# A change to a kernel

A Trainium2 kernel in Tile. Each change is traced through the code before it is run; then its result is given, and at the end why.

## The inputs

From the reference program:

~~~python
kernel_name = 'mk_adaln_d1_jaxref_r8_a389e4'
~~~

The reference program's inputs, by name, type and shape:

~~~text
L0_attn_x: float32 [16, 512, 128]
L0_attn_wq: float32 [128, 128]
L0_attn_bq: float32 [128]
L0_attn_wk: float32 [128, 128]
L0_attn_bk: float32 [128]
L0_attn_wv: float32 [128, 128]
L0_attn_bv: float32 [128]
L0_attn_wo: float32 [128, 128]
L0_attn_bo: float32 [128]
L0_ffn_gate_w: float32 [8, 128]
L0_ffn_w1: float32 [8, 128, 128]
L0_ffn_w2: float32 [8, 128, 128]
L0_ffn_w3: float32 [8, 128, 128]
L0_ffn_w1s: float32 [1, 128, 128]
L0_ffn_w2s: float32 [1, 128, 128]
L0_ffn_w3s: float32 [1, 128, 128]
L0_c: float32 [16, 128]
L0_wmod: float32 [128, 768]
~~~

## The kernel

This version passes the check below.

~~~python
import math
from contextlib import ExitStack
import numpy as np
import concourse.bass as bass
import concourse.tile as tile
from concourse import mybir
from concourse._compat import with_exitstack
F32 = mybir.dt.float32
BF16 = mybir.dt.bfloat16
I32 = mybir.dt.int32
AF = mybir.ActivationFunctionType
ALU = mybir.AluOpType
AX = mybir.AxisListType
PSUM = bass.MemoryType.PSUM
DRAM = bass.MemoryType.DRAM
P = 128
B, S, D = 16, 512, 128
H, DH, WINDOW = 16, 8, 32
E = 8
NT = S // P
QB = 64
NB = S // QB
QM = 32
KM = QM + 2 * WINDOW
U = 128
NU = S // U
G, J = 4, 4
SP = S + 2 * WINDOW
EPS = 1e-5
SCALE = DH ** -0.5
NEG = -1e30
GROUPS = (3, 3, 3, 3, 2)
SORTED = sum(GROUPS)
MAX_T = 4 * max(GROUPS)
QUAD = 4
def quads_of(nb):
    return -(-(2 * nb * NT + E - 1) // QUAD)
MAX_R = QUAD * quads_of(max(GROUPS))
@with_exitstack
def adaln_block(ctx: ExitStack, tc: tile.TileContext, x, wq, bq, wk, bk, wv, bv, wo, bo,
                gate_w, w1, w2, w3, w1s, w2s, w3s, c, wmod, k_wide, k_onehot, out):
    nc = tc.nc
    const = ctx.enter_context(tc.tile_pool(name="const", bufs=1))
    dram = ctx.enter_context(tc.tile_pool(name="dram", bufs=1, space=DRAM))
    x_p = ctx.enter_context(tc.tile_pool(name="x", bufs=6))
    wk_p = ctx.enter_context(tc.tile_pool(name="wk", bufs=3))
    def mm(o, lhsT, rhs, start=True, stop=True):
        nc.tensor.matmul(o, lhsT, rhs, start=start, stop=stop)
    small = const.tile([27, D], F32, name="small")
    nc.scalar.dma_start(out=small[0:16, :], in_=c)
    setup = ctx.enter_context(tc.tile_pool(name="setup", bufs=1))
    wmod_sb = wk_p.tile([P, QUAD, 3 * D], F32, tag="wg", name="wmod_sb", bufs=3).rearrange("p k c -> p (k c)")[:, 0 : 6 * D]
    nc.scalar.dma_start(out=wmod_sb, in_=wmod)
    n_first = 140
    wide_1 = const.tile([P, n_first], F32, name="wide_1")
    nc.sync.dma_start(out=wide_1, in_=k_wide[:, 0:n_first])
    ident = wide_1[:, 0:128]
    rank = wide_1[:, 128:136]
    head_of_row = wide_1[:, 136:140]
    xs = {}
    def load_x(b):
        if b < B:
            xs[b] = x_p.tile([P, NT, D], F32, tag="x", name=f"x{b}")
            nc.sync.dma_start(out=xs[b], in_=x[b].rearrange("(t p) d -> p t d", p=P))
    load_x(0)
    w_in_all = wk_p.tile([P, QUAD, D], F32, tag="xg", name="w_in", bufs=3)
    w_in = [w_in_all[:, n, :] for n in range(4)]
    nc.scalar.dma_start(out=w_in[0], in_=wq)
    nc.sync.dma_start(out=w_in[1], in_=wk)
    for n, v in enumerate((bq, bk)):
        nc.scalar.dma_start(out=small[24 + n : 25 + n, :], in_=v.unsqueeze(0))
    nc.sync.dma_start(out=small[16:24, :], in_=gate_w)
    nc.sync.dma_start(
        out=small[26:27, :].rearrange("o (n g c) -> o n g c", n=2, g=G),
        in_=bv.unsqueeze(0).rearrange("o (g n c) -> o n g c", n=2, g=G),
    )
    nc.sync.dma_start(out=w_in[2], in_=wv)
    packed = const.tile([P, k_onehot.shape[1]], BF16, name="packed")
    nc.sync.dma_start(out=packed, in_=k_onehot)
    ident_bf = packed[:, 0:128]
    query_of = packed[:, 128:256]
    band_m = packed[:, 256 : 256 + 3 * 4 * KM].rearrange("p (v i k) -> p v i k", v=3, i=4)
    n0 = 256 + 12 * KM
    band_w = packed[:, n0 : n0 + 2 * P].rearrange("p (h k) -> p h k", h=2)
    n0 += 2 * P
    add_w = packed[:, n0 : n0 + 3 * P].rearrange("p (v k) -> p v k", v=3)
    n0 += 3 * P
    pieces_0 = packed[:, n0 : n0 + 512]
    n0 += 512
    before = packed[:, n0 : n0 + P]
    n0 += P
    ones = packed[:, n0 : n0 + P]
    n0 += P
    onehot = packed[0 : 3 * E, n0 : n0 + E * P].rearrange("p (e k) -> p e k", e=E)
    load_x(1)
    wide_2 = const.tile([P, k_wide.shape[1] - n_first], F32, name="wide_2")
    nc.sync.dma_start(out=wide_2, in_=k_wide[:, n_first:])
    upto = wide_2[:, 0:64].rearrange("p (e k) -> p e k", e=E)
    count = wide_2[:, 64:192]
    full = wide_2[:, 192:208]
    load_x(2)
    nc.sync.dma_start(out=w_in[3], in_=wo)
    bo_rows = setup.tile([B, D], F32, name="bo_rows")
    nc.sync.dma_start(out=bo_rows, in_=bo.unsqueeze(0).to_broadcast([B, D]))
    ws_sb = const.tile([P, 3, D], F32, name="ws_sb")
    w1s_sb, w3s_sb, w2s_sb = (ws_sb[:, n, :] for n in range(3))
    experts = dram.tile([E, P, 3 * D], F32, name="experts")
    apart = const.tile([1, 1], F32, name="apart")
    zero = const.tile([P, D], F32, name="zero")
    neg_half = const.tile([P, NT], F32, name="neg_half")
    NPC = 5
    pieces_of = [const.tile([P, 4, G, 32], BF16, name=f"pieces{n}") for n in range(NPC)]
    NVO = 3
    v_own_of = [const.tile([P, 2, 4 * 8 * 32 + 16], F32, name=f"v_own{n}") for n in range(NVO)]
    smallT = const.tile([P, 27], F32, name="smallT")
    modT = const.tile([P, 6, B], F32, name="modT")
    wT = [const.tile([P, D], F32, name=f"wT{n}") for n in range(4)]
    wqT, wkT, wvT, woT = wT
    gate_wT = smallT[:, 16:24]
    bq_c, bk_c = (smallT[:, 24 + n : 25 + n] for n in range(2))
    mod_rows = dram.tile([B, 5, D], F32, name="mod_rows")
    def mod(m, b):
        return modT[:, m, b : b + 1]
    def rows_of(b, m0, m1, t):
        nc.sync.dma_start(
            out=t, in_=mod_rows[b : b + 1, m0:m1, :].rearrange("b m d -> b (m d)").to_broadcast([P, (m1 - m0) * D])
        )
    first_of = [sum(GROUPS[:g]) for g in range(len(GROUPS))] + list(range(SORTED, B))
    group_of = [g for g, nb in enumerate((*GROUPS, *[1] * (B - SORTED))) for _ in range(nb)]
    scores = [const.tile([P, nb * NT, E], F32, name=f"scores{g}") for g, nb in enumerate(GROUPS)]
    scores += [const.tile([P, NT, E], F32, name=f"scores_all{b}") for b in range(SORTED, B)]
    table = [dram.tile([MAX_R * P, D], F32, name=f"table{n}") for n in range(2)]
    result = [dram.tile([quads_of(nb) * QUAD * P, D], F32, name=f"result{g}") for g, nb in enumerate(GROUPS)]
    with ExitStack() as c1:
        act = c1.enter_context(tc.tile_pool(name="act", bufs=2))
        tiny = c1.enter_context(tc.tile_pool(name="tiny", bufs=4))
        ps_s = c1.enter_context(tc.tile_pool(name="ps_s", bufs=3, space=PSUM))
        ps_m = c1.enter_context(tc.tile_pool(name="ps_m", bufs=2, space=PSUM))
        def misc(name):
            return ps_m.tile([P, 512], F32, tag="m", name=name)
        def moments(b, name):
            stats = tiny.tile([P, NT, 6], F32, tag="stats", name=f"stats_{name}")
            mv = tiny.tile([P, NT, 2], F32, tag="mv", name=f"mv_{name}")
            for t in range(NT):
                nc.vector.bn_stats(stats[:, t, :], xs[b][:, t, :])
            for t in range(NT):
                nc.vector.bn_aggr(mv[:, t, :], stats[:, t, :])
            veps = tiny.tile([P, NT], F32, tag="veps", name=f"veps_{name}")
            rstd = tiny.tile([P, NT], F32, tag="rstd", name=f"rstd_{name}")
            shift = tiny.tile([P, NT], F32, tag="shift", name=f"shift_{name}")
            nc.gpsimd.tensor_scalar_add(veps, mv[:, :, 1], EPS)
            nc.gpsimd.tensor_tensor(rstd, veps, neg_half, ALU.pow)
            nc.gpsimd.tensor_scalar_mul(shift, mv[:, :, 0], -1.0)
            nc.gpsimd.tensor_tensor(shift, shift, rstd, ALU.mult)
            return rstd, shift
        def normalized(b, name, rstd, shift):
            xn = wk_p.tile([P, NT, D], F32, tag="xn", name=f"xn_{name}", bufs=1)
            for t in range(NT):
                nc.scalar.activation(
                    xn[:, t, :], xs[b][:, t, :], AF.Identity, bias=shift[:, t : t + 1], scale=rstd[:, t : t + 1]
                )
            return xn
        def transposed_to(ps, src):
            for t in range(NT):
                nc.tensor.transpose(ps[:, t * P : (t + 1) * P], src[:, t, :], ident)
        def padded(tag, b):
            t = act.tile([P, SP], F32, tag=tag, name=f"{tag}_{b}")
            nc.gpsimd.memset(t[:, 0:WINDOW], 0.0)
            nc.gpsimd.memset(t[:, SP - WINDOW : SP], 0.0)
            return t
        def turned_once(n, w):
            ps = misc(f"w_{n}")
            nc.tensor.transpose(ps[:, 0:D], w, ident)
            nc.vector.tensor_copy(wT[n], ps[:, 0:D])
        def modulated(m0, m1):
            ps = misc(f"mod_{m0}")
            for m in range(m0, m1):
                mm(ps[:, (m - m0) * B : (m - m0 + 1) * B], wmod_sb[:, m * D : (m + 1) * D], smallT[:, 0:B])
            nc.vector.tensor_copy(modT[:, m0:m1, :].rearrange("p m b -> p (m b)"), ps[:, 0 : (m1 - m0) * B])
        def before_first():
            half = setup.tile([B, D], F32, name="half")
            nc.scalar.activation(half, small[0:16, :], AF.Tanh, scale=0.5)
            turned_once(0, w_in[0])
            turned_once(1, w_in[1])
            nc.vector.scalar_tensor_tensor(half, half, 1.0, small[0:16, :], ALU.add, ALU.mult)
            nc.vector.tensor_scalar_mul(small[0:16, :], half, 0.5)
            ps = misc("small")
            nc.tensor.transpose(ps[:, 0:27], small, ident[0:27, 0:27])
            nc.vector.tensor_copy(smallT, ps[:, 0:27])
            modulated(0, 2)
            nc.vector.tensor_scalar_add(modT[:, 1, :], modT[:, 1, :], 1.0)
            turned_once(2, w_in[2])
        def zero_but_ones(t):
            nc.gpsimd.memset(t, 0.0)
            nc.gpsimd.memset(
                t[:, :, 0 : 4 * 8 * 32].rearrange("p s (m c) -> p s m c", c=32)[:, :, :, DH : DH + 1], 1.0
            )
        def operands():
            for t in v_own_of[:2]:
                zero_but_ones(t)
            for t in pieces_of[:2]:
                nc.gpsimd.tensor_copy(t.rearrange("p i g r -> p (i g r)"), pieces_0)
        def more_operands():
            for t in pieces_of[2:]:
                nc.gpsimd.tensor_copy(t.rearrange("p i g r -> p (i g r)"), pieces_0)
            zero_but_ones(v_own_of[2])
            nc.gpsimd.memset(zero, 0.0)
        def gate(t, shape, name):
            mag = setup.tile(shape, F32, name=f"mag_{name}")
            nc.vector.scalar_tensor_tensor(mag, t, -1.0, t, ALU.mult, ALU.max)
            nc.vector.tensor_scalar_max(mag, mag, 0.25)
            sign = setup.tile(shape, F32, name=f"sign_{name}")
            nc.vector.tensor_scalar(sign, t, 0.0, 2.0, ALU.is_ge, ALU.mult)
            nc.vector.scalar_tensor_tensor(t, sign, -1.0, mag, ALU.add, ALU.mult)
        def before_second():
            for n, w in enumerate((w1s, w3s, w2s)):
                nc.sync.dma_start(out=ws_sb[:, n, :], in_=w[0])
            ps = misc("rows")
            mm(ps[0:B, :], smallT[:, 0:B], wmod_sb[:, 2 * D : 6 * D])
            rows = wk_p.tile([P, QUAD, 3 * D], F32, tag="wg", name="setup_rows", bufs=3).rearrange("p k c -> p (k c)")[0:B, 0 : 5 * D]
            rows = rows.rearrange("b (m d) -> b m d", d=D)
            nc.vector.tensor_copy(rows[:, 0, :], ps[0:B, 0:D])
            nc.vector.tensor_copy(rows[:, 2:5, :].rearrange("p m d -> p (m d)"), ps[0:B, D : 4 * D])
            nc.vector.tensor_scalar_add(rows[:, 3, :], rows[:, 3, :], 1.0)
            for m in (0, 4):
                gate(rows[:, m, :], [B, D], f"rows{m}")
            yield
            wo_pairs = wk_p.tile([P, QUAD, D], F32, tag="xg", name="wo_pairs", bufs=3)[:, 0, :]
            nc.vector.tensor_copy(
                wo_pairs.rearrange("p (n g c) -> p n g c", n=2, g=G),
                w_in[3].rearrange("p (g n c) -> p n g c", n=2, g=G),
            )
            turned_once(3, wo_pairs)
            bv_c = setup.tile([P, B], F32, name="bv_c")
            nc.vector.tensor_copy(bv_c, smallT[:, 26:27].to_broadcast([P, B]))
            ps = misc("bo")
            mm(ps[0:B, 0:D], bv_c, wT[3])
            nc.vector.tensor_tensor(rows[:, 1, :], ps[0:B, 0:D], bo_rows, ALU.add)
            nc.vector.tensor_tensor(rows[:, 1, :], rows[:, 1, :], rows[:, 0, :], ALU.mult)
            nc.sync.dma_start(out=mod_rows[:, :, :], in_=rows)
            yield
            modulated(5, 6)
            gate(modT[:, 5, :], [P, B], "cols")
        def experts_and_zeros():
            for n, w in enumerate((w1, w3, w2)):
                nc.sync.dma_start(out=experts[:, :, n * D : (n + 1) * D], in_=w)
                yield
            for t in table:
                for n in range(0, MAX_R, 8):
                    nc.sync.dma_start(
                        out=t.rearrange("(r p) d -> p r d", p=P)[:, n : n + 8, :],
                        in_=zero.unsqueeze(1).to_broadcast([P, 8, D]),
                    )
                    yield
        class Batch:
            pass
        def project(b):
            m = made[b] = Batch()
            stat = moments(b, f"a{b}")
            yield
            xn = normalized(b, f"a{b}", *stat)
            yield
            m.hT = hT = padded("hT", b)
            ps = misc(f"xnT_{b}")
            transposed_to(ps, xn)
            nc.scalar.activation(hT[:, WINDOW : WINDOW + S], ps, AF.Identity, bias=mod(0, b), scale=mod(1, b))
            yield
            ps = misc(f"q_{b}")
            mm(ps, wqT, hT[:, WINDOW : WINDOW + S])
            qT = wk_p.tile([P, S], F32, tag="qT", name=f"qT_{b}", bufs=1)
            nc.scalar.activation(qT, ps, AF.Identity, bias=bq_c)
            m.q_own = act.tile([P, S // QM, J, QM], F32, tag="q_own", name=f"q_own_{b}")
            def separate(j):
                scaled = nc.vector.tensor_scalar_mul if b == 0 and j % 2 else nc.scalar.mul
                scaled(m.q_own[:, :, j, :], qT.rearrange("p (i q) -> p i q", q=QM), head_of_row[:, j : j + 1])
            yield
            separate(0)
            separate(1)
            yield
            ps = misc(f"k_{b}")
            mm(ps, wkT, hT[:, WINDOW : WINDOW + S])
            m.kT = kT = padded("kT", b)
            nc.scalar.activation(kT[:, WINDOW : WINDOW + S], ps, AF.Identity, bias=bk_c)
            separate(2)
            separate(3)
        def project_v(b):
            m = made[b]
            hT = m.hT
            m.v_own = []
            for half in range(2):
                ps = misc(f"v_{b}_{half}")
                for n in range(4):
                    i = half * 4 + n
                    mm(ps[:, n * D : (n + 1) * D], hT[:, i * QB : i * QB + P], wvT)
                t = v_own_of[(2 * b + half) % NVO]
                nc.scalar.copy(
                    t[:, :, 0 : 4 * 8 * 32].rearrange("p s (m c) -> p m s c", c=32)[:, :, :, 0:DH],
                    ps.rearrange("p (m s c) -> p m s c", s=2, c=DH),
                )
                m.v_own += [(t.rearrange("p s c -> p (s c)"), 8 * n) for n in range(4)]
                yield
        def edge(u):
            return 0 if u == 0 else 2 if u == NU - 1 else 1
        spare = []
        def score_banks(name):
            t = [ps_s.tile([P, 2, 512], F32, tag="s", name=f"{name}_{n}") for n in range(2)]
            return t, [t[g // 2][:, g % 2, :] for g in range(G)]
        def row_max(b, u, kT, q_own):
            neg = tiny.tile([P, 4, G], F32, tag="neg", name=f"neg_{b}_{u}")
            tiles, bank = score_banks(f"s_{b}_{u}")
            spare.append(tiles[1])
            for g in range(G):
                r = slice(32 * g, 32 * g + 32)
                mm(bank[g][:, 0 : 4 * KM], query_of[r], band_m[r, edge(u)].rearrange("p i k -> p (i k)"),
                   stop=False)
            for i in range(4):
                n = 4 * u + i
                for g in range(G):
                    r = slice(32 * g, 32 * g + 32)
                    mm(bank[g][:, i * KM : (i + 1) * KM], q_own[r, n].rearrange("p j q -> p (j q)"),
                       kT[r, n * QM : n * QM + KM], start=False, stop=i == 3)
            for n in range(2):
                nc.vector.tensor_reduce(
                    neg[:, :, 2 * n : 2 * n + 2].rearrange("p i g -> p g i"),
                    tiles[n][:, :, 0 : 4 * KM].rearrange("p g (i k) -> p g i k", i=4),
                    AX.X, ALU.max, negate=True,
                )
            pieces = pieces_of[(b * NU + u) % NPC]
            for n in range(3):
                nc.gpsimd.tensor_copy(pieces[:, :, :, n], neg)
                if n < 2:
                    nc.gpsimd.tensor_tensor(neg, neg, pieces[:, :, :, n], ALU.subtract)
            return pieces
        def shifts(b, u, pieces):
            ps = misc(f"neg_{b}_{u}")
            for i in range(4):
                mm(ps[:, i * P : (i + 1) * P], pieces[:, i].rearrange("p g r -> p (g r)"), ident_bf)
            sh = wk_p.tile([P, 512], BF16, tag="sh", name=f"sh_{b}_{u}")
            nc.scalar.copy(sh, ps)
            return sh
        def weights(b, u, kT, q_own, sh):
            tiles, bank = score_banks(f"t_{b}_{u}")
            rows = [slice(32 * g, 32 * g + 32) for g in range(G)]
            for h in range(2):
                for g in range(G):
                    mm(bank[g].rearrange("p (a h c) -> p a h c", a=2, h=2)[:, :, h, :],
                       band_w[rows[g], h, :], query_of[rows[g]].unsqueeze(1).to_broadcast([32, 2, P]),
                       start=h == 0, stop=False)
            for a in range(2):
                for g in range(G):
                    k0 = (2 * u + a) * QB
                    mm(bank[g][:, a * 256 : (a + 1) * 256], kT[rows[g], k0 : k0 + P],
                       q_own[rows[g], 4 * u + 2 * a : 4 * u + 2 * a + 2].rearrange("p h j q -> p (h j q)"),
                       start=False, stop=False)
            for g in range(G):
                mm(bank[g], add_w[rows[g], edge(u), :], sh[rows[g]], start=False)
            w = wk_p.tile([P, G, 512], F32, tag="w", name=f"w_{b}_{u}", bufs=2)
            def exp(n):
                nc.scalar.activation(w[:, 2 * n : 2 * n + 2, :], tiles[n], AF.Exp, scale=SCALE)
            exp(0)
            return w, lambda: exp(1)
        def average(b, u, w, v_own):
            t = spare.pop() if spare else ps_s.tile([P, 2, 512], F32, tag="s", name=f"o_{b}_{u}")
            spare.clear()
            w = w.rearrange("p g (a h j q) -> p g a h j q", a=2, h=2, j=J)
            for a in range(2):
                c = slice(4 * KM + a * QB, 4 * KM + (a + 1) * QB)
                v, m0 = v_own[2 * u + a]
                for s in range(2):
                    for n in range(2):
                        for g in range(G):
                            k0 = s * 4 * 8 * 32 + (m0 + 2 * g + n) * 32
                            mm(t[32 * g : 32 * g + 32, n, c], v[:, k0 : k0 + 32], w[:, g, a, :, 2 * n + s, :],
                               start=s == 0, stop=s == 1)
            raw = wk_p.tile([P, 2, U], F32, tag="raw", name=f"raw_{b}_{u}", bufs=2)
            nc.scalar.copy(raw, t[:, :, 4 * KM : 4 * KM + U])
            return raw
        def divide(b, u, raw, o):
            ps = misc(f"raw_{b}_{u}")
            for n in range(2):
                nc.tensor.transpose(ps[:, n * P : (n + 1) * P], raw[:, n, :], ident)
            both = ps[:, 0 : 2 * P].rearrange("p (k c) -> p k c", c=16)
            rec = tiny.tile([P, H], F32, tag="rec", name=f"rec_{b}_{u}", bufs=2)
            nc.vector.reciprocal(rec, both[:, :, DH])
            nc.vector.tensor_tensor(
                o[:, u, :].rearrange("p (k c) -> p k c", c=DH), both[:, :, 0:DH],
                rec.unsqueeze(2).to_broadcast([P, H, DH]), ALU.mult,
            )
        def load_rows(b):
            m = made[b]
            m.rows = wk_p.tile([P, 5, D], F32, tag="mb", name=f"mb_{b}", bufs=2)
            rows_of(b, 0, 5, m.rows.rearrange("p m d -> p (m d)"))
        def prepare(b):
            m = made[b]
            m.woT = wk_p.tile([P, D], F32, tag="wog", name=f"wog_{b}", bufs=2)
            nc.gpsimd.tensor_tensor(m.woT, woT, m.rows[:, 0, :], ALU.mult)
            nc.gpsimd.tensor_tensor(xs[b], xs[b], m.rows[:, 1, :].unsqueeze(1).to_broadcast([P, NT, D]), ALU.add)
        def finish(b):
            m = made[b]
            mb = m.rows[:, 2:5, :]
            ps = misc(f"oT_{b}")
            transposed_to(ps, m.o)
            oT = wk_p.tile([P, S], F32, tag="oT", name=f"oT_{b}", bufs=1)
            nc.scalar.copy(oT, ps)
            yield
            ps = misc(f"y_{b}")
            for t in range(NT):
                mm(ps[:, t * D : (t + 1) * D], oT[:, t * P : (t + 1) * P], m.woT)
            flat = xs[b].rearrange("p t d -> p (t d)")
            nc.vector.tensor_tensor(flat, ps, flat, ALU.add)
            stat = moments(b, f"f{b}")
            yield
            xn = normalized(b, f"f{b}", *stat)
            yield
            h2 = h2_of[b] = wk_p.tile([P, NT, D], F32, tag="h2", name=f"h2_{b}", bufs=4)
            for m, op in ((1, ALU.mult), (0, ALU.add)):
                nc.vector.tensor_tensor(h2, xn if m else h2, mb[:, m, :].unsqueeze(1).to_broadcast([P, NT, D]), op)
            yield
            ps = misc(f"h2T_{b}")
            transposed_to(ps, h2)
            h2T = h2T_of[b] = wk_p.tile([P, S], F32, tag="h2T", name=f"h2T_{b}", bufs=2)
            nc.scalar.copy(h2T, ps)
            yield
            ps = misc(f"lg_{b}")
            for t in range(NT):
                mm(ps[:, t * E : (t + 1) * E], h2T[:, t * P : (t + 1) * P], gate_wT)
            n = b - first_of[group_of[b]]
            nc.scalar.copy(
                scores[group_of[b]][:, n * NT : (n + 1) * NT, :].rearrange("p t e -> p (t e)"),
                ps[:, 0 : NT * E],
            )
            if b >= SORTED:
                routes[group_of[b]] = scores_of(b)
                return
            yield
            h = gated(f"sh_{b}", lambda o, w: mm(o, w, h2T), w1s_sb, w3s_sb)
            yield
            ps = misc(f"ys_{b}")
            for t in range(NT):
                mm(ps[:, t * D : (t + 1) * D], h[:, t * P : (t + 1) * P], w2s_sb)
            y = wk_p.tile([P, S], F32, tag="y", name=f"ysg_{b}", bufs=2)
            nc.vector.tensor_tensor(
                y.rearrange("p (t d) -> p t d", d=D), ps.rearrange("p (t d) -> p t d", d=D),
                mb[:, 2, :].unsqueeze(1).to_broadcast([P, NT, D]), ALU.mult,
            )
            nc.vector.tensor_tensor(flat, flat, y, ALU.add)
            nc.sync.dma_start(out=out[b].rearrange("(t p) d -> p t d", p=P), in_=xs[b])
            yield
        h2_of, h2T_of = {}, {}
        def gated(name, both, w_silu, w_mul):
            t = ps_s.tile([P, 2, 512], F32, tag="s", name=f"uv_{name}")
            both(t[:, 0, :], w_silu)
            both(t[:, 1, :], w_mul)
            a = wk_p.tile([P, 512], F32, tag="g", name=f"g_{name}", bufs=2)
            nc.scalar.activation(a, t[:, 0, :], AF.Tanh, scale=0.5)
            nc.vector.scalar_tensor_tensor(a, a, 1.0, t[:, 0, :], ALU.add, ALU.mult)
            h = wk_p.tile([P, 512], F32, tag="h", name=f"h_{name}", bufs=2)
            nc.vector.scalar_tensor_tensor(h, a, 0.5, t[:, 1, :], ALU.mult, ALU.mult)
            return h
        def choices(new, sc, n, top, one):
            def bc(t):
                return t.unsqueeze(2).to_broadcast([P, n, E])
            def best(p, k):
                m = top[:, k, :]
                nc.vector.tensor_reduce(m, p, AX.X, ALU.max)
                eq = new("r_eq", ["n", E])
                nc.vector.tensor_tensor(eq, p, bc(m), ALU.is_equal)
                nc.vector.tensor_tensor(eq, eq, rank.unsqueeze(1).to_broadcast([P, n, E]), ALU.mult)
                first = new("r_first", ["n"])
                nc.vector.tensor_reduce(first, eq, AX.X, ALU.max)
                one.append(new(f"r_one{k}", ["n", E]))
                nc.vector.tensor_tensor(one[k], eq, bc(first), ALU.is_equal)
            m = new("r_m", ["n"])
            nc.vector.tensor_reduce(m, sc, AX.X, ALU.max)
            nc.vector.tensor_tensor(sc, sc, bc(m), ALU.subtract)
            yield
            nc.scalar.activation(sc, sc, AF.Exp)
            yield
            tot = new("r_tot", ["n"])
            nc.vector.tensor_reduce(tot, sc, AX.X, ALU.add)
            nc.vector.reciprocal(tot, tot)
            nc.vector.tensor_tensor(sc, sc, bc(tot), ALU.mult)
            best(sc, 0)
            yield
            rest = new("r_rest", ["n", E])
            nc.vector.scalar_tensor_tensor(rest, one[0], -2.0, sc, ALU.mult, ALU.add)
            best(rest, 1)
        def maker(n, nr, g):
            def new(tag, shape, dtype=F32, bufs=1):
                most = math.prod({"n": MAX_T, "r": MAX_R}.get(k, k) for k in shape)
                shape = [{"n": n, "r": nr}.get(k, k) for k in shape]
                t = tiny.tile([P, most], dtype, tag=tag, name=f"{tag}_{g}", bufs=bufs)[:, 0 : math.prod(shape)]
                if len(shape) == 1:
                    return t
                names = "abc"[: len(shape)]
                return t.rearrange(
                    f"p ({' '.join(names)}) -> p {' '.join(names)}", **{x: k for x, k in zip(names[1:], shape[1:])}
                )
            return new
        scores_T = {}
        def scores_of(b):
            sc = scores[group_of[b]]
            new = maker(NT, 1, group_of[b])
            one = []
            yield from choices(new, sc, NT, new("r_top", [2, "n"]), one)
            nc.vector.tensor_tensor(one[0], one[0], one[1], ALU.add)
            nc.vector.tensor_tensor(sc, sc, one[0], ALU.mult)
            p = tiny.tile([P, NT, 3, E], BF16, tag="r_pieces", name=f"r_pieces_{b}", bufs=2)
            for k in range(3):
                nc.vector.tensor_copy(p[:, :, k, :], sc)
                if k < 2:
                    nc.vector.tensor_tensor(sc, sc, p[:, :, k, :], ALU.subtract)
            yield
            ps = misc(f"scT_{b}")
            for t in range(NT):
                mm(ps[0 : 3 * E, t * P : (t + 1) * P], p[:, t].rearrange("p k e -> p (k e)"), ident_bf)
            sT = tiny.tile([3 * E, S], BF16, tag="scT", name=f"scT_{b}", bufs=2)
            nc.scalar.copy(sT, ps[0 : 3 * E, :])
            yield
            scores_T[b] = sT
        def route(g):
            nb, b0 = GROUPS[g], first_of[g]
            n, nr, n_e = nb * NT, quads_of(nb) * QUAD, 4 * nb
            sc = scores[g]
            new = maker(n, nr, g)
            r = sorts[g] = Batch()
            r.top = new("r_top", [2, "n"])
            one = []
            yield from choices(new, sc, n, r.top, one)
            mk = new("r_mk", ["n", E], BF16)
            nc.vector.tensor_tensor(mk, one[0], one[1], ALU.add)
            cnt = new("r_cnt", [E])
            nc.vector.tensor_reduce(cnt, mk.rearrange("p n e -> p e n"), AX.X, ALU.add)
            cnt_b = new("r_cntb", [E], BF16)
            nc.vector.tensor_copy(cnt_b, cnt)
            yield
            yield
            ps = misc(f"rk_{g}")
            mm(ps[:, 0 : n * E], before, mk.rearrange("p n e -> p (n e)"), stop=n == 1)
            for k in range(1, n):
                mm(ps[:, k * E : n * E], ones, mk[:, 0 : n - k].rearrange("p n e -> p (n e)"), start=False, stop=k == n - 1)
            mm(ps[:, 256 : 256 + E], ones, cnt_b)
            cmp_ = new("r_cmp", [E, 16])[:, :, 0:n_e]
            nc.vector.tensor_tensor(
                cmp_, ps[:, 256 : 256 + E].unsqueeze(2).to_broadcast([P, E, n_e]),
                full[:, 0:n_e].unsqueeze(1).to_broadcast([P, E, n_e]), ALU.is_gt,
            )
            tiles = new("r_tiles", [E])
            nc.vector.tensor_reduce(tiles, cmp_, AX.X, ALU.add)
            sq = new("r_sq", [E, E])
            nc.vector.tensor_tensor(sq, upto, tiles.unsqueeze(1).to_broadcast([P, E, E]), ALU.mult)
            ends = new("r_ends", [E])
            nc.vector.tensor_reduce(ends, sq, AX.X, ALU.add)
            start = new("r_start", [E])
            nc.vector.tensor_tensor(start, ends, tiles, ALU.subtract)
            slot = new("r_slot", ["n", E])
            nc.vector.scalar_tensor_tensor(
                slot, start.unsqueeze(1).to_broadcast([P, n, E]), float(P),
                ps[:, 0 : n * E].rearrange("p (n e) -> p n e", e=E), ALU.mult, ALU.add,
            )
            yield
            pos = new("r_pos", [2, "n"])
            for k in range(2):
                nc.vector.tensor_tensor(one[k], one[k], slot, ALU.mult)
                nc.vector.tensor_reduce(pos[:, k, :], one[k], AX.X, ALU.add)
            r.pos = new("r_posi", [2, "n"], I32, bufs=3)
            nc.vector.tensor_copy(r.pos, pos)
            past = new("r_past", ["r", E - 1])
            nc.vector.tensor_tensor(
                past, ends[:, 0 : E - 1].unsqueeze(1).to_broadcast([P, nr, E - 1]),
                count[:, 0:nr].unsqueeze(2).to_broadcast([P, nr, E - 1]), ALU.is_le,
            )
            expert = new("r_expert", ["r"])
            nc.vector.tensor_reduce(expert, past, AX.X, ALU.add)
            r.expert = new("r_experti", ["r"], I32, bufs=3)
            nc.vector.tensor_copy(r.expert, expert)
            scatters.append(scatter(g))
            yield
        def scatter(g):
            r = sorts[g]
            r.stored = []
            for b in range(first_of[g], first_of[g] + GROUPS[g]):
                n0 = (b - first_of[g]) * NT
                for k in range(2):
                    rows = None
                    for t in range(NT):
                        while t % 2 == 0 and not two_free():
                            yield
                        if rows is None:
                            rows = wk_p.tile([P, NT, D], F32, tag="rows", name=f"rows_{b}_{k}", bufs=2)
                            nc.gpsimd.tensor_tensor(
                                rows, h2_of[b], r.top[:, k, n0 : n0 + NT].unsqueeze(2).to_broadcast([P, NT, D]),
                                ALU.mult,
                            )
                        nc.gpsimd.memset(apart, 0.0)
                        stored = nc.gpsimd.indirect_dma_start(
                            out=table[g % 2][:, :],
                            out_offset=bass.IndirectOffsetOnAxis(ap=r.pos[:, k, n0 + t : n0 + t + 1], axis=0),
                            in_=rows[:, t, :], in_offset=None,
                        ).ins
                        tc.declare_no_dep(stored, group=f"stored{g}", reason="other rows")
                        tc.add_to_no_dep_group(f"stored{g}", stored)
                        r.stored.append(stored)
            yield
        sorts, scatters = {}, []
        n_places, window = [0], []
        def two_free():
            if not window:
                return False
            raw = window.pop()
            if raw is not None:
                nc.gpsimd.tensor_copy(apart, raw[0:1, 0, 0:1])
            return True
        def fetch_rows(g, q):
            r = sorts[g]
            x = wk_p.tile([P, QUAD, D], F32, tag="xg", name=f"xg_{g}_{q}", bufs=3)
            load = nc.sync.dma_start(
                out=x, in_=table[g % 2].rearrange("(t p) d -> p t d", p=P)[:, q * QUAD : (q + 1) * QUAD, :]
            ).ins
            for stored in r.stored:
                tc.add_manual_dep(
                    load, stored.name,
                    mybir.DependencyInfo(mybir.DependencyClass.Sync, mybir.DependencyReason.DATA), reason="rows",
                )
            return x
        def fetch_weights(g, q):
            w = wk_p.tile([P, QUAD, 3 * D], F32, tag="wg", name=f"wg_{g}_{q}", bufs=3)
            for k in range(QUAD):
                s = q * QUAD + k
                e = nc.sync.value_load(sorts[g].expert[0:1, s : s + 1], min_val=0, max_val=E - 1)
                nc.sync.dma_start(out=w[:, k, :], in_=experts[bass.ds(e, 1)].rearrange("e p c -> p (e c)"))
            return w
        def turned(g, q, x):
            ps = misc(f"xT_{g}_{q}")
            transposed_to(ps, x)
            xT = wk_p.tile([P, 512], F32, tag="xT", name=f"xT_{g}_{q}", bufs=2)
            nc.scalar.copy(xT, ps)
            return xT
        def hidden(g, q, xT, w):
            def both(o, n):
                for k in range(QUAD):
                    mm(o[:, k * P : (k + 1) * P], w[:, k, n * D : (n + 1) * D], xT[:, k * P : (k + 1) * P])
            return gated(f"{g}_{q}", both, 0, 1)
        def outcome(g, q, h, w):
            ps = misc(f"ye_{g}_{q}")
            for k in range(QUAD):
                mm(ps[:, k * D : (k + 1) * D], h[:, k * P : (k + 1) * P], w[:, k, 2 * D : 3 * D])
            y = wk_p.tile([P, QUAD, D], F32, tag="ye", name=f"ye_{g}_{q}", bufs=2)
            nc.scalar.copy(y.rearrange("p k d -> p (k d)"), ps)
            nc.scalar.dma_start(
                out=result[g].rearrange("(t p) d -> p t d", p=P)[:, q * QUAD : (q + 1) * QUAD, :], in_=y
            )
        def combined(g, b):
            r = sorts[g]
            ys = []
            for k in range(2):
                y = None
                for t in range(NT):
                    while t % 2 == 0 and not two_free():
                        yield
                    if y is None:
                        y = wk_p.tile([P, NT, D], F32, tag="yg", name=f"yg_{b}_{k}", bufs=4)
                    s = (b - first_of[g]) * NT + t
                    nc.gpsimd.indirect_dma_start(
                        out=y[:, t, :], out_offset=None, in_=result[g][:, :],
                        in_offset=bass.IndirectOffsetOnAxis(ap=r.pos[:, k, s : s + 1], axis=0),
                    )
                ys.append(y)
            gb = wk_p.tile([P, D], F32, tag="gb", name=f"gb_{b}", bufs=2)
            rows_of(b, 4, 5, gb)
            xb = wk_p.tile([P, NT, D], F32, tag="xb", name=f"xb_{b}", bufs=2)
            x_dram = out[b].rearrange("(t p) d -> p t d", p=P)
            nc.sync.dma_start(out=xb, in_=x_dram)
            yield
            yield
            yield
            nc.vector.tensor_tensor(ys[0], ys[0], ys[1], ALU.add)
            nc.vector.tensor_tensor(ys[0], ys[0], gb.unsqueeze(1).to_broadcast([P, NT, D]), ALU.mult)
            nc.vector.tensor_tensor(xb, ys[0], xb, ALU.add)
            yield
            yield
            nc.sync.dma_start(out=x_dram, in_=xb)
        def combine(g):
            active, todo, n = [], list(range(first_of[g], first_of[g] + GROUPS[g])), 0
            while active or todo:
                if todo and n % 4 == 0:
                    active.append(combined(g, todo.pop(0)))
                n += 1
                active = [a for a in active if next(a, 0) is None]
                yield
        def scaled(b, e):
            if e == E:
                return h2T_of[b]
            ps = misc(f"b_{b}_{e}")
            mm(ps, onehot[:, e, :], scores_T[b])
            xe = wk_p.tile([P, S], F32, tag="rows", name=f"xe_{b}_{e}", bufs=2)
            nc.vector.tensor_tensor(xe, ps, h2T_of[b], ALU.mult)
            return xe
        def matrices(e):
            if e == E:
                return w1s_sb, w3s_sb, w2s_sb
            return [every[e // 4][:, e % 4, n * D : (n + 1) * D] for n in range(3)]
        def load_every(n):
            w = wk_p.tile([P, G, 512], F32, tag="w", name=f"every{n}", bufs=2)
            nc.sync.dma_start(out=w[:, :, 0 : 3 * D], in_=experts[4 * n : 4 * n + 4].rearrange("e p c -> p e c"))
            every.append(w)
        def added(b, e, h):
            mm(sums[b % 2], matrices(e)[2], h, start=e == E, stop=e == E - 1)
        def stored(b):
            y = wk_p.tile([P, S], F32, tag="y", name=f"ya_{b}", bufs=2)
            nc.scalar.mul(y, sums[b % 2], mod(5, b))
            yield
            ps = misc(f"yaT_{b}")
            for t in range(NT):
                nc.tensor.transpose(ps[:, t * P : (t + 1) * P], y[:, t * P : (t + 1) * P], ident)
            flat = xs[b].rearrange("p t d -> p (t d)")
            nc.vector.tensor_tensor(flat, ps, flat, ALU.add)
            nc.sync.dma_start(out=out[b].rearrange("(t p) d -> p t d", p=P), in_=xs[b])
        every, sums = [], []
        FETCH = 2
        stream = [(g, q) for g, nb in enumerate(GROUPS) for q in range(quads_of(nb))]
        fetched, in_a, in_b, combines = [], [], [], []
        n_fetched, n_done, n_sorted = [0], [0], [0]
        def fetch_some():
            while n_fetched[0] < len(stream) and len(fetched) < FETCH:
                g, q = stream[n_fetched[0]]
                if g >= n_sorted[0]:
                    return
                fetched.append((g, q, fetch_rows(g, q), fetch_weights(g, q), n_places[0]))
                n_fetched[0] += 1
        def beat_c():
            if in_b and n_places[0] - in_b[0][4] >= 3:
                g, q, h, w, _ = in_b.pop(0)
                outcome(g, q, h, w)
                n_done[0] += 1
                if q == quads_of(GROUPS[g]) - 1:
                    combines.append(combine(g))
        def beat_b():
            if in_a and n_places[0] - in_a[0][4] >= 3:
                g, q, xT, w, _ = in_a.pop(0)
                in_b.append((g, q, hidden(g, q, xT, w), w, n_places[0]))
        def beat_a():
            if fetched and n_places[0] - fetched[0][4] >= 6:
                g, q, x, w, _ = fetched.pop(0)
                in_a.append((g, q, turned(g, q, x), w, n_places[0]))
        def combining():
            while combines:
                if next(combines[0], 0) is None:
                    return
                combines.pop(0)
        def routing():
            for g, r in list(routes.items()):
                if next(r, 0) is None and g < len(GROUPS):
                    return
        def scattering():
            if scatters and next(scatters[0], 0) is not None:
                scatters.pop(0)
                n_sorted[0] += 1
        raw_of = []
        AHEAD = 3
        steps = [(b, u) for b in range(B) for u in range(NU)]
        made, maxima = {}, {}
        projects, values, finishes, routes = {}, {}, {}, {}
        def projecting(b):
            if b < B:
                if b not in projects:
                    projects[b] = project(b)
                    values[b] = project_v(b)
                next(projects[b], None)
        def projecting_v(b):
            if b < B:
                next(values[b], None)
        def finishing(b):
            if 0 <= b < B and b in finishes:
                next(finishes[b], None)
        def finished(b):
            if 0 <= b < SORTED and group_of[b] not in routes and b == first_of[group_of[b]] + GROUPS[group_of[b]] - 1:
                routes[group_of[b]] = route(group_of[b])
        places = {
            (0, 0): [lambda b: load_x(b + 3), lambda b: projecting(b + 2), lambda b: late(beat_c, b)],
            (0, 1): [lambda b: finishing(b - 2), lambda b: late(beat_b, b)],
            (0, 2): [lambda b: finishing(b - 1), lambda b: late(beat_a, b), lambda b: combining()],
            (0, 3): [lambda b: finishing(b - 2), lambda b: projecting(b + 2), lambda b: combining()],
            (1, 0): [lambda b: beat_c(), lambda b: finishing(b - 1), lambda b: projecting_v(b + 1)],
            (1, 1): [lambda b: beat_b(), lambda b: combining()],
            (1, 2): [lambda b: beat_a(), lambda b: projecting(b + 2)],
            (1, 3): [lambda b: finishing(b - 1), lambda b: combining()],
            (2, 0): [lambda b: beat_c(), lambda b: finishing(b - 1)],
            (2, 1): [lambda b: beat_b(), lambda b: combining()],
            (2, 2): [lambda b: beat_a(), lambda b: finishing(b - 1)],
            (2, 3): [lambda b: load_rows(b), lambda b: projecting(b + 2), lambda b: finishing(b - 1),
                     lambda b: combining()],
            (3, 0): [lambda b: beat_c(), lambda b: projecting_v(b + 1), lambda b: finished(b - 1),
                     lambda b: projecting(b + 2)],
            (3, 1): [lambda b: beat_b(), lambda b: prepare(b), lambda b: combining()],
            (3, 2): [lambda b: beat_a(), lambda b: projecting(b + 2)],
            (3, 3): [lambda b: combining()],
        }
        def late(beat, b):
            if b >= B - 3:
                beat()
        def between(b, u, n):
            for f in places.get((u, n), []):
                f(b)
            if n < 3 or b == B - 1:
                routing()
            if n == 0 and raw_of:
                window[:] = [None, None, raw_of[-1]]
                scattering()
                combining()
                window.clear()
            n_places[0] += 1
            fetch_some()
        def look_ahead(n):
            if n < len(steps):
                b, u = steps[n]
                maxima[b, u] = row_max(b, u, made[b].kT, made[b].q_own)
        def transposed(n):
            if n < len(steps):
                maxima[steps[n]] = shifts(*steps[n], maxima[steps[n]])
        def divided(step, raw):
            b, u = step[0:2]
            divide(b, u, raw, made[b].o)
            if u == NU - 1:
                finishes[b] = finish(b)
        with tc.manual_schedule():
            nc.gpsimd.memset(neg_half, -0.5)
            projecting(0)
            before_first()
            operands()
            for _ in range(5):
                projecting(0)
            look_ahead(0)
            projecting(1)
            projecting_v(0)
            projecting_v(0)
            look_ahead(1)
            projecting(1)
            more_operands()
            transposed(0)
            projecting(1)
            look_ahead(2)
            projecting(1)
            once = before_second()
            copies = experts_and_zeros()
            spare.clear()
            pending = None
            for n, (b, u) in enumerate(steps):
                m = made[b]
                if u == 0:
                    m.o = act.tile([P, NT, D], F32, tag="o", name=f"o_{b}")
                w, other_half = weights(b, u, m.kT, m.q_own, maxima.pop((b, u)))
                if pending is not None:
                    raw = average(*pending)
                    raw_of[:] = [raw]
                other_half()
                transposed(n + 1)
                between(b, u, 0)
                if pending is not None:
                    divided(pending, raw)
                if n == 0:
                    projecting(1)
                between(b, u, 1)
                if n == 0:
                    projecting(1)
                look_ahead(n + AHEAD)
                between(b, u, 2)
                if n < 3:
                    next(once, None)
                next(copies, None)
                between(b, u, 3)
                pending = (b, u, w, m.v_own)
            beat_c()
            beat_b()
            divided(pending, average(*pending))
            for n in range(2):
                load_every(n)
            units = [(b, e) for b in range(SORTED, B) for e in (E, *range(E))]
            t = ps_s.tile([P, 2, 512], F32, tag="s", name="sums")
            sums += [t[:, n, :] for n in range(2)]
            x_next = h_last = None
            stores = []
            def tick():
                for b in range(B - 3, B):
                    finishing(b)
                routing()
                window[:] = [None, None]
                scattering()
                combining()
                window.clear()
                n_places[0] += 2
                fetch_some()
            while units or x_next or h_last or stores or len(stream) > n_done[0] or combines:
                tick()
                beat_a()
                stores = [r for r in stores if next(r, 0) is None]
                x_now, x_next = x_next, None
                if units and units[0][0] in h2T_of and (units[0][1] == E or units[0][0] in scores_T):
                    x_next = (*units[0], scaled(*units.pop(0)))
                beat_b()
                h_now = None
                if x_now:
                    b, e, xe = x_now
                    h_now = b, e, gated(f"all_{b}_{e}", lambda o, n: mm(o, matrices(e)[n], xe), 0, 1)
                tick()
                beat_c()
                if h_last:
                    added(*h_last)
                    if h_last[1] == E - 1:
                        stores.append(stored(h_last[0]))
                h_last = h_now
            assert n_done[0] == len(stream) and not combines
def _constants():
    import ml_dtypes
    p = np.arange(P)
    head_of_row = (p[:, None] % 32) // DH == np.arange(J)
    rank = np.broadcast_to(8.0 - np.arange(E), (P, E))
    wide = np.concatenate(
        [
            np.eye(P),
            rank,
            head_of_row,
            np.broadcast_to(np.tril(np.ones((E, E))).reshape(1, -1), (P, E * E)),
            np.broadcast_to(np.arange(P), (P, P)),
            np.broadcast_to(np.arange(16) * P, (P, 16)),
        ],
        1,
    ).astype(np.float32)
    query_of = p[:, None] % 32 == p % 32
    q, k = p[:, None] % 32, np.arange(KM)
    near = (k >= q) & (k <= q + 2 * WINDOW)
    band_m = np.broadcast_to(near[:, None, None, :], (P, 3, 4, KM)).copy()
    band_m[:, 0, 0] &= k >= WINDOW
    band_m[:, 2, 3] &= k < QM + WINDOW
    q, k = np.arange(QB)[:, None], p
    near = (k >= q) & (k <= q + 2 * WINDOW)
    band_w = np.tile(np.where(near, 0.0, NEG).reshape(2, 32, P).transpose(1, 0, 2), (G, 1, 1))
    add_w = np.zeros((G, 32, 3, P))
    add_w[:, 0:3] = 1.0
    add_w[:, 3, 0] = np.where(k < WINDOW, NEG, 0.0)
    add_w[:, 4, 2] = np.where(k >= P - WINDOW, NEG, 0.0)
    pieces_0 = np.zeros((P, 4, G, 32))
    pieces_0[:, 0:2, :, 3] = 1.0
    pieces_0[:, 2:4, :, 4] = 1.0
    onehot = np.zeros((P, E, P))
    onehot[: 3 * E] = np.tile(np.eye(E), (3, 1))[:, :, None]
    packed = np.concatenate(
        [
            np.eye(P),
            query_of,
            np.where(band_m, 0.0, NEG).reshape(P, -1),
            band_w.reshape(P, -1),
            add_w.reshape(P, -1),
            pieces_0.reshape(P, -1),
            np.triu(np.ones((P, P)), 1),
            np.ones((P, P)),
            onehot.reshape(P, -1),
        ],
        1,
    ).astype(ml_dtypes.bfloat16)
    return np.ascontiguousarray(wide), np.ascontiguousarray(packed)
_INS = ["L0_attn_x", "L0_attn_wq", "L0_attn_bq", "L0_attn_wk", "L0_attn_bk", "L0_attn_wv",
        "L0_attn_bv", "L0_attn_wo", "L0_attn_bo", "L0_ffn_gate_w", "L0_ffn_w1", "L0_ffn_w2",
        "L0_ffn_w3", "L0_ffn_w1s", "L0_ffn_w2s", "L0_ffn_w3s", "L0_c", "L0_wmod"]
def kernel(**inputs):
    import concourse.bacc as _bacc
    from concourse.bass_utils import run_bass_kernel_spmd as _run
    nc = _bacc.Bacc("TRN2", target_bir_lowering=False, num_devices=1)
    arrays, args = {}, []
    given = [(n, inputs[n]) for n in _INS]
    given += zip(("k_wide", "k_onehot"), _constants())
    for name, a in given:
        a = np.ascontiguousarray(a)
        arrays[f"in_{name}_dram"] = a
        args.append(
            nc.dram_tensor(f"in_{name}_dram", a.shape, mybir.dt.from_np(a.dtype), kind="ExternalInput").ap()
        )
    args.append(nc.dram_tensor("out_0_dram", (B, S, D), F32, kind="ExternalOutput").ap())
    with tile.TileContext(nc) as tc:
        adaln_block(tc, *args)
    r = _run(nc, [arrays], core_ids=[0])
    return r.results[0]["out_0_dram"]
~~~

## The check

Each version is built for the chip and then run in the instruction-level simulator with its race detector on. The run must end, and the outputs must be finite and agree with the reference within bounds. A version can fail by a data race, a semaphore race, a deadlock, NaN or inf, wrong values, a read of memory that it has not written, or a refusal by the build. The simulator fills memory that was never written with NaN and refuses most reads of bytes that still belong to an earlier tile. Tile gives a tile its slot at its first write; tiles of one tag take their slots in the order in which the code first writes them, while other ready work may be reordered; a deadlock over slots is found when the kernel is built.

## Change 1, to the kernel above

~~~diff
--- before.py
+++ after.py
@@ -502,7 +502,7 @@
             sc = scores[group_of[b]]
             new = maker(NT, 1, group_of[b])
             one = []
-            yield from choices(new, sc, NT, new("r_top", [2, "n"]), one)
+            yield from choices(new, sc, NT, new("r_top", [2, "n"], bufs=3), one)
             nc.vector.tensor_tensor(one[0], one[0], one[1], ALU.add)
             nc.vector.tensor_tensor(sc, sc, one[0], ALU.mult)
             p = tiny.tile([P, NT, 3, E], BF16, tag="r_pieces", name=f"r_pieces_{b}", bufs=2)
@@ -524,7 +524,7 @@
             sc = scores[g]
             new = maker(n, nr, g)
             r = sorts[g] = Batch()
-            r.top = new("r_top", [2, "n"])
+            r.top = new("r_top", [2, "n"], bufs=3)
             one = []
             yield from choices(new, sc, n, r.top, one)
             mk = new("r_mk", ["n", E], BF16)
@@ -563,7 +563,7 @@
             for k in range(2):
                 nc.vector.tensor_tensor(one[k], one[k], slot, ALU.mult)
                 nc.vector.tensor_reduce(pos[:, k, :], one[k], AX.X, ALU.add)
-            r.pos = new("r_posi", [2, "n"], I32, bufs=3)
+            r.pos = new("r_posi", [2, "n"], I32, bufs=5)
             nc.vector.tensor_copy(r.pos, pos)
             past = new("r_past", ["r", E - 1])
             nc.vector.tensor_tensor(
@@ -579,28 +579,32 @@
         def scatter(g):
             r = sorts[g]
             r.stored = []
-            for b in range(first_of[g], first_of[g] + GROUPS[g]):
+            def scaled_rows(b, k):
+                rows = wk_p.tile([P, NT, D], F32, tag="rows", name=f"rows_{b}_{k}", bufs=2)
                 n0 = (b - first_of[g]) * NT
-                for k in range(2):
-                    rows = None
-                    for t in range(NT):
-                        while t % 2 == 0 and not two_free():
-                            yield
-                        if rows is None:
-                            rows = wk_p.tile([P, NT, D], F32, tag="rows", name=f"rows_{b}_{k}", bufs=2)
-                            nc.gpsimd.tensor_tensor(
-                                rows, h2_of[b], r.top[:, k, n0 : n0 + NT].unsqueeze(2).to_broadcast([P, NT, D]),
-                                ALU.mult,
-                            )
-                        nc.gpsimd.memset(apart, 0.0)
-                        stored = nc.gpsimd.indirect_dma_start(
-                            out=table[g % 2][:, :],
-                            out_offset=bass.IndirectOffsetOnAxis(ap=r.pos[:, k, n0 + t : n0 + t + 1], axis=0),
-                            in_=rows[:, t, :], in_offset=None,
-                        ).ins
-                        tc.declare_no_dep(stored, group=f"stored{g}", reason="other rows")
-                        tc.add_to_no_dep_group(f"stored{g}", stored)
-                        r.stored.append(stored)
+                nc.vector.tensor_tensor(
+                    rows, h2_of[b], r.top[:, k, n0 : n0 + NT].unsqueeze(2).to_broadcast([P, NT, D]), ALU.mult
+                )
+                return rows
+            todo = [(b, k) for b in range(first_of[g], first_of[g] + GROUPS[g]) for k in range(2)]
+            ahead = scaled_rows(*todo[0])
+            yield
+            for i, (b, k) in enumerate(todo):
+                rows, n0 = ahead, (b - first_of[g]) * NT
+                for t in range(NT):
+                    while t % 2 == 0 and not two_free():
+                        yield
+                    nc.gpsimd.memset(apart, 0.0)
+                    stored = nc.gpsimd.indirect_dma_start(
+                        out=table[g % 2][:, :],
+                        out_offset=bass.IndirectOffsetOnAxis(ap=r.pos[:, k, n0 + t : n0 + t + 1], axis=0),
+                        in_=rows[:, t, :], in_offset=None,
+                    ).ins
+                    tc.declare_no_dep(stored, group=f"stored{g}", reason="other rows")
+                    tc.add_to_no_dep_group(f"stored{g}", stored)
+                    r.stored.append(stored)
+                if i + 1 < len(todo):
+                    ahead = scaled_rows(*todo[i + 1])
             yield
         sorts, scatters = {}, []
         n_places, window = [0], []
@@ -805,7 +809,7 @@
             if n < 3 or b == B - 1:
                 routing()
             if n == 0 and raw_of:
-                window[:] = [None, None, raw_of[-1]]
+                window[:] = [None, raw_of[-1]]
                 scattering()
                 combining()
                 window.clear()
@@ -853,8 +857,8 @@
                 if pending is not None:
                     raw = average(*pending)
                     raw_of[:] = [raw]
+                transposed(n + 1)
                 other_half()
-                transposed(n + 1)
                 between(b, u, 0)
                 if pending is not None:
                     divided(pending, raw)
~~~

### Trace

1. The hunks in order:
   - `scores_of` and `route`: tag `r_top` goes from 1 to 3 slots of 96 B.
   - `route`: `r_posi` goes from 3 to 5 slots of 96 B.
   - `scatter`: the row product moves from GpSimd to VectorE. It is written one item ahead in tag `rows` (2 slots), with a new `yield` after the first.
   - `between`: the window shrinks from three entries to two.
   - Main loop: `transposed(n + 1)` now precedes `other_half()`. This touches `m` PSUM, `sh`, and the order on ScalarE.

2. Space, in bytes per partition.
   - `const`: 46400. `x`: 12288. `setup`: 3264.
   - `wk` totals 108544: wg 18432, xg 6144, xn+qT+oT 6144, sh 3072, w 16384, raw 2048, mb 5120, wog 1024, h2 8192, seven tags of 4096, yg 8192, gb 1024, xb 4096.
   - `act`: 29696. `tiny`: 9216, with r_top 288 and r_posi 480.
   - The sum is 209408. The limit is about 208 KiB, so about 3.3 KiB is left; the growth is 384 B. PSUM still needs 3*2+2 = 8 banks.

3. Legality of the new VectorE product. `rows`, `h2_of[b]` and the broadcast `r.top` are all F32 in SBUF, start at partition 0 and have shape [128,4,128]. `r.top` is written in `best` before `scatters.append(scatter(g))`, and h2 is written in `finish`. The DMA reading `rows` has a tracked edge to the VectorE write; the no-dep group is named `stored{g}` and joins only the scatters.

4. When does a scatter run? `route` needs seven `next` calls. For g=3 it is made at (12,3,0), and the seventh comes at (13,1,0), where `scattering()` follows at once. Call 1 writes rows_9_0 and yields. Call 2 at (13,2) pops both entries, issues four DMAs, writes rows_9_1 and yields at an empty window. Call 7 at (14,3) issues item 5, and call 8 at (15,0) returns. Each group of three takes 8 of its 12 steps, so scatters do not pile up.

5. Slots of `rows`. Item i+1 is written after item i's DMAs are issued, and takes the slot of item i-1, whose DMAs were issued a call earlier. Every wait points backwards in program order.

6. Does `xe` (same tag) in the tail catch an `ahead` tile whose DMAs come later? `route(4)` is made at (14,3,0); its seventh call is (15,0,3). Scatter calls fall at (15,1), (15,2), (15,3), tick 1, tick 2, tick 3. Item 3's DMAs go out in tick 2. The first unit is (14,E), which returns `h2T_of[b]` without a `rows` tile. The first `xe` can come only after tick 3, so the tag holds no unread row tile by then.

7. Is h2 (4 slots) held too long? h2_4 is written in batch 5 and needs h2_0, last read by rows_0_1 at (4,2). h2_5 in batch 6 needs rows_1_1, at (5,0). h2_6 in batch 7 needs rows_2_1, at (5,2). For g=3: h2_13 in batch 14 needs (13,2), h2_14 in batch 15 needs (14,0), and h2_15 needs (14,2). All precede.

8. Is a table overwritten before it is fetched? Group 0 is sorted at (6,0). `beat_a` at (6,1,2) sees 102-97 = 5 < 6, so quads are taken at (6,2), (6,3), three in batch 7 and three in batch 8. Scatter(2) writes `table[0]` from (10,2). Group 1 is fetched by batch 11; scatter(3) writes from (13,2). Group 2 is sorted at (12,0) and its eighth quad is taken at (14,1,2); scatter(4) writes from (15,2). The order of the code keeps the values right.

9. Combines get fewer pops: 24 per group period, 12 for scatter and 12 for the gathers.
   - Combine(0) is appended at (9,2,0). Its third batch gathers at (12,0) and (12,1), and its store is issued at (12,2,3).
   - Combine(1) starts at (12,3,0): A gathers at (12,3) and (13,0), B's first half at (13,1), second at (15,0), C's first half at (15,1).
   - Scatter(4) then takes (15,2), (15,3), ticks 1 and 2, so C's second half is at tick 3 and its store at tick 8.

10. Do starved combines exhaust `xb` (2 slots)? The danger is three batches gathering back to back with one `next` per tick: the third would load `xb` a tick before the first stores. In combine(1), A is stored in batch 13 and B by about (15,1), before C's `xb` at tick 3. Combine(2) starts at tick 9 with no scatter left: A gathers at ticks 9-10 and stores at 15, while B is appended at 13 and C at 17 by `n % 4 == 0`. C's load therefore follows A's store. `yg` with 4 slots closes likewise, since A's adds come before C's first gather. Combines 3 and 4 have the same spacing.

11. Life of `r.pos`: group 1's indices are now read until tick 3, after group 4's copy at (15,0,3). Five slots for five groups mean no reuse. `r_experti` with 3 slots: group 4 takes group 1's, last read by a `value_load` in batch 11.

12. `r_top`: seven tiles over three slots. g3 takes g0's slot, g4 takes g1's, scores 14 takes g2's, and scores 15 takes g3's, last read at (14,2). All reads are issued earlier.

13. Window: `pop()` gives `raw` first, so `nc.gpsimd.tensor_copy(apart, raw[0:1, 0, 0:1])` still reads the current step's raw, of two slots. If scatter's call 1 pops nothing, `combining()` uses both entries.

14. The swap: `shifts` for n+1 reads pieces written by an earlier `row_max`, and writes an `m` bank whose last readers were issued before. `exp(1)` reads `tiles[1]` of a live tile from ps_s. `sh` has 3 slots and sh_n was read in `weights`. No slot waits on a later instruction.

15. Weighing: nothing found is a fault. The riskiest new access is the row tile written ahead across yields, closed by item 3's DMAs in tick 2, ahead of any `xe`. Next comes the starved combine, closed by `if todo and n % 4 == 0` with combine(2) starting only at tick 9. The forecast is a pass.

Verdict before the run: it passes the check (chance of passing: 85 in 100).

### Result

The version passed the check.

## Why change 1 passed

A near version deadlocked:

~~~text
DeadlockException: Deadlock detected!
Tile wg_3_3_11742 (needed by I-11752, InstDMACopy from kernel.py::635) is waiting for a slot of tag 'wg' of pool 'wk' (bufs=3); all of that tag's slots are held by wg_3_0_11137, wg_3_1_11180, wg_3_2_11547.
Tile r_top_5_11596 (needed by I-11707, InstTensorReduce from kernel.py::465) is waiting for a slot of tag 'r_top' of pool 'tiny' (bufs=1); all of that tag's slots are held by r_top_4_10961.
If the tiles on a line above must be live at the same time, raise bufs= for their tag or give some of them another tag.
  line 983, in kernel: with tile.TileContext(nc) as tc:
~~~

From that version to this one:

~~~diff
--- before.py
+++ after.py
@@ -503,5 +503,5 @@
             new = maker(NT, 1, group_of[b])
             one = []
-            yield from choices(new, sc, NT, new("r_top", [2, "n"]), one)
+            yield from choices(new, sc, NT, new("r_top", [2, "n"], bufs=3), one)
             nc.vector.tensor_tensor(one[0], one[0], one[1], ALU.add)
             nc.vector.tensor_tensor(sc, sc, one[0], ALU.mult)
@@ -525,5 +525,5 @@
             new = maker(n, nr, g)
             r = sorts[g] = Batch()
-            r.top = new("r_top", [2, "n"])
+            r.top = new("r_top", [2, "n"], bufs=3)
             one = []
             yield from choices(new, sc, n, r.top, one)
~~~

The weak place is `r_top`. `scatter(4)` still needs group 4's tile when `scores_of(14)` first writes its own.

By the code, `route(4)` makes its seventh call at (15,0,3). `scaled_rows` then reads `r.top` at (15,1), (15,2), (15,3) and tick 1. `finish(14)` sets `routes[5]` at (15,2,3), and the third `routing()` call, at (15,3,1), runs `nc.vector.tensor_reduce(m, p, AX.X, ALU.max)` into `r_top_5`.

In the main loop `scattering()` runs only at `n == 0`, so the product of (15,3) comes before that write and only the last product, in tick 1, comes after it. Reduce and product are both on VectorE, whose instructions `with tc.manual_schedule():` keeps in written order. With one slot, the reduce waits for `r_top_4`, while the last product, which would free it, stands behind the reduce. The near version's message names this wait: `r_top_5_11596` at `InstTensorReduce`, slot held by `r_top_4_10961`. The `wg_3_3_11742` line is likely a consequence.

`bufs=3` in `new("r_top", [2, "n"], bufs=3)` gives `r_top_5` a slot whose readers come earlier in program order, and those two lines are all that differs.

In the earlier passing kernel one slot sufficed because, with three entries in the window, `scatter(4)` made its last product at (15,3,0), before the reduce at (15,3,1).

The trace in hindsight. The forecast was right. Step 12 decides it: seven tiles over three slots, with the tile for batch 14 taking the slot of group 2. It gives the lifetimes but not the VectorE queue order that makes one slot fatal, and step 15 ranks the `rows` tile and the combines as riskier instead. Recounted: 209408 B in step 2, the calls of steps 4 and 6, the h2 reads of step 7 and the table order of step 8. The result settles the open slot doubts on `rows`, `xb` and `yg` for the build and the simulator. A chip run is not run.

To carry over. When, under `tc.manual_schedule()`, a product that reads a pool tile moves onto the engine that also first writes the tile that is to take its slot, check whether the remaining reads stand behind that write in the queue; if so, give the tag another slot or put the reads ahead of the write.
